# A change to a kernel

A Trainium2 kernel in raw Bass. Each change is traced through the code before it is run; then its result is given, and at the end why.

## The inputs

The reference program's inputs, by name, type and shape:

~~~text
x: float32 [4, 2048, 512]
ctx_768: float32 [4, 77, 384]
g_xattn: float32 [1]
g_ffn: float32 [1]
L0_xattn_Wq: float32 [512, 512]
L0_xattn_Wk: float32 [384, 512]
L0_xattn_Wv: float32 [384, 512]
L0_xattn_Wo: float32 [512, 512]
L0_xattn_bo: float32 [512]
L0_ffn_w_gate: float32 [2048, 512]
L0_ffn_w_up: float32 [2048, 512]
L0_ffn_w_down: float32 [512, 2048]
~~~

## The kernel

This version passes the check below. Parts that the changes do not touch are left out, as marked.

~~~python
from contextlib import ExitStack
import concourse.bass as bass
from concourse import mybir
ALU = mybir.AluOpType
ACT = mybir.ActivationFunctionType
AX = mybir.AxisListType.X
F32 = mybir.dt.float32
F32R = mybir.dt.float32r
BF16 = mybir.dt.bfloat16
P = 128
BATCH, SEQ, DIM = 4, 2048, 512
KEYS, CTX = 77, 384
HEADS, HEAD = 8, 64
INNER = HEADS * HEAD
FFN = 2048
TILES = BATCH * SEQ // P
# ... lines 17 to 20 left out
DC = DIM // P
CC = CTX // P
HP = HEADS // 2
PAIR_KEYS = 2 * KEYS
ALL_KEYS = HEADS * KEYS
HALF_KEYS = ALL_KEYS // 2
KC = -(-ALL_KEYS // P)
LAST_ROWS = ALL_KEYS - (KC - 1) * P
PROBS = KC * P
FC = FFN // P
HALF = FFN // 2
WEIGHT = DC * FFN
PIECES = 4
PIECE = WEIGHT // PIECES
SCALE = float(HEAD) ** -0.5
# ... lines 36 to 39 left out
def multiply_scores(nc, s_ps, x_high, x_low, a_sb, c):
    for x_part, parts in ((x_high, (0, 1)), (x_low, (0,))):
        for a in parts:
            for n in range(2):
                last = nc.tensor.matmul(s_ps[:, n, 0:HALF_KEYS], x_part[:, c, :],
                                        a_sb[:, a, c, n * HALF_KEYS:(n + 1) * HALF_KEYS],
                                        start=(c == 0 and x_part is x_high and a == 0),
                                        stop=(c == DC - 1 and x_part is x_low))
    return last
class Kept:
    pass
def gated_block(nc, x_tok, x_feat, ctx_t, wk, wv, wq_t, wo, bo, gates, wg_t, wu_t, wd_t, out, a_scr, v_scr):
    with ExitStack() as keep:
        def sb(name, shape, dt):
            return keep.enter_context(nc.sbuf_tensor(name, shape, dt))
        kept = Kept()
        kept.ident_f = sb("ident_f", [P, P], F32)
        kept.neg_half = sb("neg_half", [P, 1], F32)
        kept.w_gate = sb("w_gate", [P, DC, FFN], BF16)
        kept.w_up = sb("w_up", [P, DC, FFN], BF16)
        kept.w_down = sb("w_down", [P, FC, DIM], BF16)
        kept.hidden_unit = sb("hidden_unit", [P, 1], F32)
        kept.down_unit = sb("down_unit", [P, 1], F32)
        kept.down_inv = sb("down_inv", [P, 1], F32)
        kept.a_raw = sb("a_raw", [P, DC, ALL_KEYS], F32)
        kept.v_raw = sb("v_raw", [P, KC, DIM], F32)
        kept.xf_sb = sb("xf_sb", [P, 2, DC, P], F32)
        kept.staged = sb("staged", [P, WEIGHT], F32)
        with nc.sbuf_tensor("staged_up", [P, WEIGHT], F32) as kept.staged_up:
            pass
        kept.a_sb = sb("a_sb", [P, 2, DC, ALL_KEYS], F32R)
        kept.xf_high = sb("xf_high", [P, 2, DC, P], F32R)
        kept.xf_low = sb("xf_low", [P, 2, DC, P], F32R)
        kept.x_sb = sb("x_sb", [P, 2, DIM], F32)
        sb("staged_up_rest", [P, WEIGHT - 2 * DC * ALL_KEYS - 4 * DC * P - 2 * DIM], F32)
        kept.s_ps = keep.enter_context(nc.psum_tensor("s_ps", [P, 2, 512], F32))
        kept.x_loaded = [keep.enter_context(nc.semaphore(f"x_loaded{n}")) for n in range(2)]
        kept.xf_loaded = [keep.enter_context(nc.semaphore(f"xf_loaded{n}")) for n in range(2)]
        kept.a_high_done = keep.enter_context(nc.semaphore("a_high_done"))
        kept.a_split_done = keep.enter_context(nc.semaphore("a_split_done"))
        kept.xf_high_done = keep.enter_context(nc.semaphore("xf_high_done"))
        kept.xf_low_done = keep.enter_context(nc.semaphore("xf_low_done"))
        kept.scores_done = keep.enter_context(nc.semaphore("scores_done"))
        prepare(nc, x_tok, x_feat, ctx_t, wk, wv, wq_t, wo, bo, gates, wg_t, wu_t, wd_t, a_scr, v_scr, kept)
        run_tiles(nc, x_tok, x_feat, out, a_scr, v_scr, kept)
def prepare(nc, x_tok, x_feat, ctx_t, wk, wv, wq_t, wo, bo, gates, wg_t, wu_t, wd_t, a_scr, v_scr, kept):
# ... lines 86 to 92 left out
    with ExitStack() as ctx:
        def sb(name, shape, dt):
            return ctx.enter_context(nc.sbuf_tensor(name, shape, dt))
        def sem(name):
            return ctx.enter_context(nc.semaphore(name))
        ctx_sb = sb("ctx_sb", [P, CC, BATCH * KEYS], F32)
        wkv_sb = sb("wkv_sb", [P, 2, CC, INNER], F32)
        wq_sb = sb("wq_sb", [P, HP, DIM], F32)
        wo_sb = sb("wo_sb", [P, HP, DIM], F32)
        wq_sum = sb("wq_sum", [P, HP], F32)
        wq_mean = sb("wq_mean", [P, HP], F32)
        k_pairs = sb("k_pairs", [P, HP, BATCH, PAIR_KEYS], F32)
        v_t = sb("v_t", [P, HP, BATCH * KEYS], F32)
        v_pairs = sb("v_pairs", [P, HP, ALL_KEYS], F32)
        A_RING = DC
        a_out = sb("a_out", [P, A_RING, ALL_KEYS], F32)
        V_OUT_RING = 2 * CC * INNER // DIM
        v_out = wkv_sb[:, :, :, :].rearrange("p w c n -> p (w c) n")
        bo_sb = sb("bo_sb", [1, DIM], F32)
        ones = sb("ones", [P, P], F32)
        gate_row = sb("gate_row", [1, 2], F32)
        gate_tanh = sb("gate_tanh", [P, 2], F32)
        part_sums = sb("part_sums", [P, 3, WEIGHT // 512], F32)
        row_sums = sb("row_sums", [P, 3], F32)
        unit = sb("unit", [P, 3], F32)
        inv_unit = sb("inv_unit", [P, 3], F32)
        gate_q = sb("gate_q", [P, 1], F32)
# ... lines 120 to 125 stand in the diff
        v_ps = ctx.enter_context(nc.psum_tensor("v_ps", [P, 4, 512], F32))
        value_banks = [v_ps[:, q, 0:BATCH * KEYS] for q in range(HP)]
        misc_ps = v_ps[:, 3, :]
        V_RING = 3
        ctx_loaded, wk_loaded, wv_loaded = sem("ctx_loaded"), sem("wk_loaded"), sem("wv_loaded")
        q_loaded, wo_loaded = sem("q_loaded"), sem("wo_loaded")
        gates_loaded, bo_loaded = sem("gates_loaded"), sem("bo_loaded")
        weight_loaded = [[sem(f"weight_loaded{m}_{p}") for p in range(PIECES)] for m in range(3)]
        ones_ready, zeros_ready = sem("ones_ready"), sem("zeros_ready")
        ident_zeroed, ident_ready = sem("ident_zeroed"), sem("ident_ready")
        k_done, v_done = sem("k_done"), sem("v_done")
        k_taken, v_taken, v_placed = sem("k_taken"), sem("v_taken"), sem("v_placed")
        wq_summed, wq_meaned, wq_centred = sem("wq_summed"), sem("wq_meaned"), sem("wq_centred")
        gates_spread, tanh_done, bo_scaled = sem("gates_spread"), sem("tanh_done"), sem("bo_scaled")
        a_done, a_taken = sem("a_done"), sem("a_taken")
        vo_done, vo_taken = sem("vo_done"), sem("vo_taken")
        a_stored = [sem(f"a_stored{s}") for s in range(A_RING)]
        v_stored = [sem(f"v_stored{s}") for s in range(V_OUT_RING)]
# ... lines 144 to 149 stand in the diff
            return P if c < KC - 1 else LAST_ROWS
        def chunk_pairs(c):
            return range(c * P // PAIR_KEYS, (c * P + chunk_rows(c) - 1) // PAIR_KEYS + 1)
        def piece(m, p):
            return (staged, staged_up)[m % 2][:, PIECE * p:PIECE * (p + 1)]
        with nc.Block() as block:
            @block.sync
            def _(sp):
                sp.dma_start(ctx_sb[:, :, :], ctx_t).then_inc(ctx_loaded, 16)
                sp.dma_start(wkv_sb[:, 0, :, :], wk).then_inc(wk_loaded, 16)
                sp.dma_start(wkv_sb[:, 1, :, :], wv).then_inc(wv_loaded, 16)
                sp.dma_start(wq_sb[:, :, :], wq_t).then_inc(q_loaded, 16)
                sp.dma_start(wo_sb[:, :, :], wo).then_inc(wo_loaded, 16)
                for m, w in enumerate((wg_t, wu_t)):
                    for p in range(PIECES):
                        sp.dma_start(piece(m, p), w[:, PIECE * p:PIECE * (p + 1)]).then_inc(weight_loaded[m][p], 16)
                for n in range(2):
                    sp.dma_start(xf_sb[:, n, :, :], x_feat[n]).then_inc(xf_loaded[n], 16)
                sp.wait_ge(bo_scaled, 1)
                sp.dma_start(v_raw[LAST_ROWS:LAST_ROWS + 1, KC - 1, :], bo_sb[:, :]).then_inc(bo_stored, 16)
                for b in range(1, BATCH):
                    sp.dma_start(v_scr[b, LAST_ROWS:LAST_ROWS + 1, KC - 1, :], bo_sb[:, :]).then_inc(bo_stored, 16)
                for b in range(1, BATCH):
                    if b == BATCH - 1:
                        sp.wait_ge(weight_done, 2 * PIECES)
                        for n in range(2):
                            sp.dma_start(x_sb[:, n, :], x_tok[n]).then_inc(x_loaded[n], 16)
                    for c in range(DC):
                        n = b * DC + c
                        sp.wait_ge(a_taken, n + 1)
                        sp.dma_start(a_scr[b, :, c, :], a_out[:, n % A_RING, :]).then_inc(a_stored[n % A_RING], 16)
                    for c in range(KC):
                        n = b * KC + c
                        rows = chunk_rows(c)
                        sp.wait_ge(vo_taken, n + 1)
                        sp.dma_start(v_scr[b, 0:rows, c, :], v_out[0:rows, n % V_OUT_RING, :]).then_inc(v_stored[n % V_OUT_RING], 16)
                sp.wait_ge(bo_stored, 16 * BATCH)
                for s in range(A_RING):
                    sp.wait_ge(a_stored[(DC + s) % A_RING], 16 * len(range(DC, BATCH * DC)[s::A_RING]))
                for s in range(V_OUT_RING):
                    sp.wait_ge(v_stored[(KC + s) % V_OUT_RING], 16 * len(range(KC, BATCH * KC)[s::V_OUT_RING]))
            @block.gpsimd
            def _(pool):
                nc.gpsimd.memset(ones[:, :], 1.0).then_inc(ones_ready, 1)
                nc.gpsimd.memset(k_pairs[:, :, :, :], 0.0).then_inc(zeros_ready, 1)
                nc.gpsimd.memset(v_pairs[:, :, :], 0.0).then_inc(zeros_ready, 1)
                nc.gpsimd.memset(neg_half[:, :], -0.5)
                nc.gpsimd.memset(ident_f[:, :], 0.0).then_inc(ident_zeroed, 1)
# ... lines 198 to 203 stand in the diff
                                            ALU.subtract).then_inc(xf_low_done, 1)
            @block.tensor
            def _(pe):
                def project(banks, w, done):
                    for q in range(HP):
                        for c in range(CC):
                            last = nc.tensor.matmul(banks[q], wkv_sb[:, w, c, P * q:P * (q + 1)], ctx_sb[:, c, :],
                                                    start=(c == 0), stop=(c == CC - 1))
                    last.then_inc(done, 1)
                def fold_keys(b):
                    for c in range(DC):
                        n = b * DC + c
                        if n >= 2:
                            pe.wait_ge(a_taken, n - 1)
                        for q in range(HP):
                            col = (q % 2) * PAIR_KEYS
                            last = nc.tensor.matmul(fold_ps[n % 2][:, q // 2, col:col + PAIR_KEYS], wq_sb[:, q, P * c:P * (c + 1)],
                                                    k_pairs[:, q, b, :], start=True, stop=True)
                        last.then_inc(a_done, 1)
                def fold_values(b, chunks):
                    pe.wait_ge(v_placed, b + 1)
                    for c in chunks:
                        n = b * KC + c
# ... lines 227 to 229 left out
                        for q in pairs:
                            last = nc.tensor.matmul(v_ps[0:rows, n % V_RING, :], v_pairs[:, q, P * c:P * c + rows],
                                                    wo_sb[:, q, :], start=(q == pairs[0]), stop=(q == pairs[-1]))
                        last.then_inc(vo_done, 1)
                def total(m):
                    pe.wait_ge(rows_summed, m + 1)
                    nc.tensor.matmul(misc_ps[:, 4 + m:5 + m], ones[:, :], row_sums[:, m:m + 1],
# ... lines 237 to 247 left out
                pe.wait_ge(v_taken, 1)
# ... lines 249 to 251 left out
                fold_values(0, range(KC - 1))
                total(0)
                fold_values(0, range(KC - 1, KC))
# ... lines 255 to 257 left out
                fold_values(1, range(2, KC))
                fold_keys(2)
                fold_values(2, range(KC))
                fold_keys(3)
                total(2)
                fold_values(3, range(KC))
                pe.wait_ge(xf_low_done, 1)
                pe.wait_ge(a_taken, BATCH * DC)
                for c in range(DC):
                    pe.wait_ge(a_split_done, c + 1)
                    last = multiply_scores(nc, s_ps, xf_high[:, 0, :, :], xf_low[:, 0, :, :], a_sb, c)
                last.then_inc(scores_done, 1)
            @block.scalar
            def _(act):
                def take_keys(b, c):
                    n = b * DC + c
                    act.wait_ge(a_done, n + 1)
                    if b == 0:
                        there = a_raw[:, c, :]
                    else:
                        there = a_out[:, n % A_RING, :]
                        if n >= DC + A_RING:
                            act.wait_ge(a_stored[n % A_RING], 16 * ((n - DC) // A_RING))
                    nc.scalar.activation(there.rearrange("p (s n) -> p s n", s=2),
                                         fold_ps[n % 2][:, :, 0:HALF_KEYS], ACT.Copy).then_inc(a_taken, 1)
                def take_values(b, c):
                    n = b * KC + c
                    rows = chunk_rows(c)
                    act.wait_ge(vo_done, n + 1)
                    if b == 0:
                        there = v_raw[0:rows, c, :]
                    else:
                        there = v_out[0:rows, n % V_OUT_RING, :]
                        if n >= KC + V_OUT_RING:
                            act.wait_ge(v_stored[n % V_OUT_RING], 16 * ((n - KC) // V_OUT_RING))
                    nc.scalar.activation(there, v_ps[0:rows, n % V_RING, :], ACT.Copy,
                                         scale=gate_tanh[0:rows, 0:1]).then_inc(vo_taken, 1)
                def scale_weight(m, p):
                    act.wait_ge(inv_done, m + 1)
                    nc.scalar.activation(piece(m, p), piece(m, p), ACT.Copy,
                                         scale=inv_unit[:, m:m + 1]).then_inc(weight_scaled, 1)
# ... lines 299 to 304 stand in the diff
                act.wait_ge(k_done, 1)
                for q in range(HP):
                    for h in range(2):
                        rows = slice(HEAD * h, HEAD * (h + 1))
                        last = nc.scalar.activation(
                            k_pairs[rows, q, :, KEYS * h:KEYS * (h + 1)],
                            key_banks[q][rows, :].rearrange("p (b j) -> p b j", b=BATCH), ACT.Copy, scale=SCALE)
                last.then_inc(k_taken, 1)
                act.wait_ge(v_done, 1)
                for q in range(HP):
                    last = nc.scalar.activation(v_t[:, q, :], v_ps[:, q, 0:BATCH * KEYS], ACT.Copy)
                last.then_inc(v_taken, 1)
                for c in range(DC):
                    take_keys(0, c)
                act.wait_ge(gates_spread, 1)
                nc.scalar.activation(gate_tanh[:, :], misc_ps[:, 0:2], ACT.Tanh).then_inc(tanh_done, 1)
                act.wait_ge(tanh_done, 1)
                act.wait_ge(bo_loaded, 16)
                nc.scalar.activation(bo_sb[:, :], bo_sb[:, :], ACT.Copy, scale=gate_tanh[0:1, 0:1]).then_inc(bo_scaled, 1)
                take_values(0, 0)
                take_values(0, 1)
                take_values(0, 2)
                scale_weight(0, 0)
                take_values(0, 3)
                take_values(0, 4)
                scale_weight(0, 1)
                take_keys(1, 0)
                take_keys(1, 1)
                scale_weight(0, 2)
                load_down(0)
                take_keys(1, 2)
                take_keys(1, 3)
                scale_weight(0, 3)
                load_down(1)
                take_values(1, 0)
                take_values(1, 1)
                scale_weight(1, 0)
                load_down(2)
                take_values(1, 2)
                take_values(1, 3)
                scale_weight(1, 1)
                load_down(3)
                take_values(1, 4)
                take_keys(2, 0)
                scale_weight(1, 2)
                take_keys(2, 1)
# ... lines 351 to 359 stand in the diff
                    act.wait_ge(xf_loaded[n], 16)
                    nc.scalar.activation(xf_high[:, n, :, :], xf_sb[:, n, :, :], ACT.Copy).then_inc(xf_high_done, 1)
                take_values(3, 0)
                for c in range(DC):
                    nc.scalar.activation(a_sb[:, 0, c, :], a_raw[:, c, :], ACT.Copy).then_inc(a_high_done, 1)
# ... lines 365 to 379 stand in the diff
                    nc.vector.tensor_reduce(part_sums[:, m, parts * p:parts * (p + 1)],
                                            piece(m, p).rearrange("p (s n) -> p s n", s=parts),
                                            axis=AX, op=ALU.add, apply_absolute_value=True).then_inc(parts_summed, 1)
# ... lines 383 to 388 stand in the diff
                                            ALU.mult, ALU.max).then_inc(unit_done, 1)
                    dve.wait_ge(unit_done, m + 1)
                    nc.vector.reciprocal(inv_unit[:, m:m + 1], unit[:, m:m + 1]).then_inc(inv_done, 1)
                def ternary(m, p, w):
                    n = PIECES * m + p
                    dve.wait_ge(weight_scaled, n + 1)
                    nc.vector.tensor_scalar(piece(m, p), piece(m, p), 1.0, -1.0, ALU.min, ALU.max).then_inc(weight_clipped, 1)
# ... lines 396 to 401 stand in the diff
                nc.vector.tensor_scalar(wq_mean[:, :], wq_sum[:, :], 1.0 / DIM, None, ALU.mult).then_inc(wq_meaned, 1)
                dve.wait_ge(wq_meaned, 1)
                for q in range(HP):
# ... lines 405 to 413 stand in the diff
                measure(1, 0)
# ... lines 415 to 421 stand in the diff
                sum_rows(1)
                ternary(0, 2, w_gate)
# ... lines 424 to 439 stand in the diff
                nc.vector.tensor_scalar(down_q[:, :], unit[:, 2:3], 1.0 / QMAX, None, ALU.mult).then_inc(units_step, 1)
                dve.wait_ge(inv_done, 3)
                dve.wait_ge(units_step, 3)
                nc.vector.tensor_tensor(gate_sq[:, :], gate_q[:, :], gate_q[:, :], ALU.mult).then_inc(units_step, 1)
                dve.wait_ge(units_step, 4)
                nc.vector.tensor_tensor(hidden_unit[:, :], gate_sq[:, :], up_q[:, :], ALU.mult)
                nc.vector.tensor_copy(down_inv[:, :], inv_unit[:, 2:3])
                dve.wait_ge(tanh_done, 1)
                nc.vector.tensor_tensor(down_unit[:, :], down_q[:, :], gate_tanh[:, 1:2], ALU.mult)
                for c in range(DC):
                    dve.wait_ge(a_high_done, c + 1)
                    nc.vector.tensor_tensor(a_sb[:, 1, c, :], a_raw[:, c, :], a_sb[:, 0, c, :].bitcast(F32),
                                            ALU.subtract).then_inc(a_split_done, 1)
def run_tiles(nc, x_tok, x_feat, out, a_scr, v_scr, kept):
    ident_f, neg_half = kept.ident_f, kept.neg_half
    w_gate, w_up, w_down, staged = kept.w_gate, kept.w_up, kept.w_down, kept.staged
    hidden_unit, down_unit, down_inv = kept.hidden_unit, kept.down_unit, kept.down_inv
    a_raw, v_raw, a_sb, x_sb, xf_sb, xf_high, xf_low = (kept.a_raw, kept.v_raw, kept.a_sb, kept.x_sb, kept.xf_sb,
                                                        kept.xf_high, kept.xf_low)
    s_ps, x_loaded, xf_loaded = kept.s_ps, kept.x_loaded, kept.xf_loaded
# ... lines 460 to 464 left out
    with ExitStack() as ctx:
        def sb(name, shape, dt):
            return ctx.enter_context(nc.sbuf_tensor(name, shape, dt))
        def sem(name):
            return ctx.enter_context(nc.semaphore(name))
        v_sb = sb("v_sb", [P, 2, KC, DIM], F32R)
# ... lines 471 to 495 left out
        xq_t = sb("xq_t", [P, 2, DC, P], BF16)
# ... lines 497 to 509 left out
        gu_ps = ctx.enter_context(nc.psum_tensor("gu_ps", [P, 2, 2, 512], F32))
        o_ps = ctx.enter_context(nc.psum_tensor("o_ps", [P, 512], F32))
        y_ps = ctx.enter_context(nc.psum_tensor("y_ps", [P, 512], F32))
        scores = s_ps[:, :, 0:HALF_KEYS].rearrange("p s (h j) -> p s h j", j=KEYS)
# ... lines 514 to 516 left out
        v_parts = ((slice(0, P), slice(0, KC - 1)), (slice(0, LAST_ROWS + 1), slice(KC - 1, KC)))
        probs_used = probs[:, 0:ALL_KEYS]
        probs_by_half = probs_used.rearrange("p (s h j) -> p s h j", s=2, j=KEYS)
        probs_by_head = probs_used.rearrange("p (h j) -> p h j", j=KEYS)
# ... lines 521 to 547 left out
        class Step:
# ... lines 549 to 577 left out
            def has(self, d):
                return not self.fixed or 0 <= QUAD * self.k + self.o + d < TILES
# ... lines 580 to 595 left out
        def steps_by_batch(eng, step, values, split_keys, split_values):
            first_steps(eng, step)
            with eng.Fori(1, BATCH) as b:
# ... lines 599 to 614 left out
        with nc.Block() as block:
            @block.sync
            def _(sp):
                def load_folded(b):
                    sp.wait_ge(a_split_done, DC * b)
                    sp.dma_start(a_raw[:, :, :], a_scr[b]).then_inc(a_loaded, 16)
                    sp.wait_ge(v_split_done, KC * b)
                    sp.dma_start(v_raw[:, 0:KC - 1, :], v_scr[b, :, 0:KC - 1, :]).then_inc(v_loaded, 16)
                    sp.dma_start(v_raw[0:LAST_ROWS + 1, KC - 1, :], v_scr[b, 0:LAST_ROWS + 1, KC - 1, :]).then_inc(v_loaded, 16)
# ... lines 624 to 638 left out
                def step(s):
                    if s.has(-2):
# ... lines 641 to 643 left out
                    if s.has(-1):
                        turn_hidden(s, -1, 0)
                        turn_hidden(s, -1, 1)
                    if s.has(4):
                        wait(sp, xf_low_done, s.through(2))
                        load_xf(s, 4)
                    if s.has(3):
                        wait(sp, x1_done, s.through(1))
                        load_x(s, 3)
                    if s.has(1):
# ... lines 654 to 661 left out
                with sp.Fori(1, BATCH - 1) as b:
# ... lines 663 to 673 left out
            def _(pool):
# ... lines 675 to 679 left out
                def split_keys(b):
                    pool.wait_ge(a_high_done, DC * b + DC)
                    nc.gpsimd.tensor_tensor(a_sb[:, 1, :, :], a_raw[:, :, :], a_sb[:, 0, :, :].bitcast(F32),
                                            ALU.subtract).then_inc(a_split_done, DC)
                def split_values(b):
                    pool.wait_ge(v_high_done, KC * b + KC)
                    for rows, c in v_parts:
                        nc.gpsimd.tensor_tensor(v_sb[rows, 1, c, :], v_raw[rows, c, :], v_sb[rows, 0, c, :].bitcast(F32),
                                                ALU.subtract).then_inc(v_split_done, c.stop - c.start)
                def root(ready, s, d, rstd, var_eps, done):
                    wait(pool, ready, s.through(d))
                    nc.gpsimd.tensor_tensor(rstd[:, :], var_eps[:, :], neg_half[:, :], ALU.pow).then_inc(done, 1)
                def normalise(s, d):
                    wait(pool, inv_done, s.through(d))
                    inv = prob_inv[:, :].rearrange("p (h u) -> p h u", u=1).to_broadcast([P, HEADS, KEYS])
                    nc.gpsimd.tensor_tensor(probs_by_head, probs_by_head, inv, ALU.mult).then_inc(probs_ready, 1)
                def step(s):
                    if s.has(2):
                        root(var1_ready, s, 2, rstd1, var_eps1, rstd1_done)
                    if s.has(3):
                        low_part(s, 3)
                    if s.has(1):
                        root(var2_ready, s, 1, rstd2, var_eps2, rstd2_done)
                    if s.has(2):
# ... lines 704 to 711 stand in the diff
                def high_part(s, d):
                    wait(act, xf_loaded[s.par(d)], s.loads(d))
                    wait(act, scores_done, s.before(d - 1))
                    nc.scalar.activation(xf_high[:, s.par(d), :, :], xf_sb[:, s.par(d), :, :], ACT.Copy).then_inc(xf_high_done, 1)
                def split_keys(b):
                    act.wait_ge(a_loaded, 16 * b)
                    act.wait_ge(scores_done, TILES_PER_BATCH * b)
                    nc.scalar.activation(a_sb[:, 0, :, :], a_raw[:, :, :], ACT.Copy).then_inc(a_high_done, DC)
                def split_values(b):
                    wait(act, v_loaded, 32 * b)
                    wait(act, attn_done, TILES_PER_BATCH * b)
                    for rows, c in v_parts:
                        nc.scalar.activation(v_sb[rows, 0, c, :], v_raw[rows, c, :], ACT.Copy).then_inc(v_high_done, c.stop - c.start)
                def scale_down(p):
                    cols = slice(PIECE * p, PIECE * (p + 1))
                    nc.scalar.activation(staged[:, cols], staged[:, cols], ACT.Copy, scale=down_inv[:, 0:1]).then_inc(weight_scaled, 1)
                def exponentials(s, d):
                    wait(act, rstd1_done, s.through(d))
                    wait(act, shifted, s.through(d))
                    nc.scalar.activation(probs_used, probs_used, ACT.Exp, scale=rstd1[:, 0:1]).then_inc(exp_done, 1)
# ... lines 732 to 744 left out
                def mark_hidden(s, d):
                    wait(act, h_scale_done, s.through(d))
                    wait(act, hq_done[0], s.before(d))
                    if s.opens(-d):
                        wait(act, weight_done, PIECES)
# ... lines 750 to 762 left out
                def step(s):
                    if s.has(1):
                        probs_high(s, 1)
                    if s.has(-1):
                        mark_hidden(s, -1)
                    if s.has(0):
                        relu_half(s, 0)
                        square_half(s, 0)
                    if s.has(-1):
                        unmark_hidden(s, -1)
                    if s.has(3):
# ... lines 774 to 777 left out
                    if s.has(1):
                        mark_input(s, 1)
                    if s.has(0):
                        relu_half(s, 1)
                    if s.has(2):
                        exponentials(s, 2)
                    if s.has(0):
# ... lines 785 to 792 left out
            def _(pe):
                def make_scores(s, d):
                    wait(pe, xf_low_done, s.through(d))
                    wait(pe, pt_low_done, s.before(d))
                    wait(pe, a_split_done, s.batch_chunks(d, DC))
                    for c in range(DC):
                        last = multiply_scores(nc, s_ps, xf_high[:, s.par(d), :, :], xf_low[:, s.par(d), :, :], a_sb, c)
                    last.then_inc(scores_done, 1)
                def transpose_probs(s, d):
                    wait(pe, probs_ready, s.through(d))
                    for c in range(KC):
                        cols = P if c < KC - 1 else LAST_ROWS + 1
                        last = nc.tensor.transpose(pt_ps[0:cols, P * c:P * (c + 1)], probs[:, P * c:P * c + cols], ident_f[:, :])
                    last.then_inc(pt_done, 1)
                def attend(s, d):
                    wait(pe, pt_low_done, s.through(d))
                    wait(pe, x1_done, s.before(d))
                    wait(pe, v_split_done, s.batch_chunks(d, KC))
                    for c in range(KC):
                        rows = P if c < KC - 1 else LAST_ROWS + 1
                        for pt, v in ((pt_high, 0), (pt_high, 1), (pt_low, 0)):
                            last = nc.tensor.matmul(o_ps[:, :], pt[0:rows, P * c:P * (c + 1)], v_sb[0:rows, v, c, :],
                                                    start=(c == 0 and pt is pt_high and v == 0),
                                                    stop=(c == KC - 1 and pt is pt_low))
                    last.then_inc(attn_done, 1)
                def gate_up(s, n):
                    if n == 0:
                        wait(pe, xq_turned, s.turns(0))
                    wait(pe, hidden_done[1 - n], s.count(n))
                    for m, w, done in ((0, w_gate, gate_done), (1, w_up, up_done)):
                        for q in range(2):
                            cols = slice(HALF * n + 512 * q, HALF * n + 512 * (q + 1))
                            for c in range(DC):
                                last = nc.tensor.matmul(gu_ps[:, m, q, :], xq_t[:, s.par(0), c, :], w[:, c, cols],
                                                        start=(c == 0), stop=(c == DC - 1))
                        last.then_inc(done[n], 1)
                def down(s, d):
                    if s.opens(-d):
                        wait(pe, weight_done, PIECES)
                    wait(pe, y_done, s.before(d))
                    for c in range(FC):
                        for n in range(2):
                            if c == n * FC // 2:
                                wait(pe, hq_turned[n], s.turns(d))
                        last = nc.tensor.matmul(y_ps[:, :], hq_t[:, c, :], w_down[:, c, :],
                                                start=(c == 0), stop=(c == FC - 1))
                    last.then_inc(down_done, 1)
                def step(s):
                    if s.has(1):
# ... lines 842 to 854 stand in the diff
            def _(dve):
                def aggregate(mean_var, stats, stats_done, s, d, aggr_done):
                    dve.wait_ge(ones_placed, 1)
                    wait(dve, stats_done, s.through(d))
                    nc.vector.bn_aggr(mean_var[:, :], stats[:, :]).then_inc(aggr_done, 1)
                    wait(dve, aggr_done, s.through(d))
                def input_stats(s, d):
                    wait(dve, x_loaded[s.par(d)], s.loads(d))
                    nc.vector.bn_stats(stats1[:, :], x_sb[:, s.par(d), :]).then_inc(stats1_done, 1)
                    aggregate(mean_var1, stats1, stats1_done, s, d, aggr1_done)
                    nc.vector.tensor_scalar(var_eps1[:, :], mean_var1[:, 1:2], EPS, None, ALU.add).then_inc(var1_ready, 1)
                def top_scores(s, d):
                    wait(dve, scores_done, s.through(d))
                    nc.vector.tensor_reduce(score_max[:, :].rearrange("p (s h) -> p s h", s=2), scores,
                                            axis=AX, op=ALU.max).then_inc(max_done, 1)
                def shift_scores(s, d):
                    wait(dve, max_done, s.through(d))
                    wait(dve, pt_done, s.before(d))
                    top = score_max[:, :].rearrange("p (s h u) -> p s h u", s=2, u=1).to_broadcast([P, 2, HEADS // 2, KEYS])
                    nc.vector.tensor_tensor(probs_by_half, scores, top, ALU.subtract).then_inc(shifted, 1)
                def sum_probs(s, d):
                    wait(dve, exp_done, s.through(d))
                    nc.vector.tensor_reduce(prob_sum[:, :], probs_by_head, axis=AX, op=ALU.add).then_inc(sums_done, 1)
# ... lines 878 to 883 left out
                def hidden_half(s, n):
# ... lines 885 to 888 left out
                    nc.vector.tensor_tensor(hidden[:, cols], relu_sq, up_ps, ALU.mult).then_inc(hidden_done[n], 1)
                def top_half(s, n):
                    cols = slice(HALF * n, HALF * (n + 1))
                    wait(dve, hidden_done[n], s.through(0))
                    nc.vector.tensor_reduce(half_max[:, n:n + 1], hidden[:, cols], axis=AX, op=ALU.max,
                                            apply_absolute_value=True).then_inc(half_max_done, 1)
                def hidden_scales(s):
                    unit = hidden_scale[:, s.par(0):s.par(0) + 1]
                    wait(dve, half_max_done, 2 * s.through(0))
                    nc.vector.tensor_reduce(h_max[:, :], half_max[:, :], axis=AX, op=ALU.max).then_inc(h_max_done, 1)
                    wait(dve, h_max_done, s.through(0))
                    wait(dve, hidden_scale_done, s.through(0))
                    nc.vector.tensor_scalar(h_top[:, :], h_max[:, :], unit, EPS, ALU.mult, ALU.max).then_inc(h_top_done, 1)
# ... lines 902 to 904 left out
                    nc.vector.tensor_scalar(h_scale[:, :], h_inv[:, :], unit, QMAX, ALU.mult, ALU.mult).then_inc(h_scale_done, 1)
                    nc.vector.tensor_tensor(y_scale[:, s.par(0):s.par(0) + 1], h_top[:, :], down_unit[:, :],
                                            ALU.mult).then_inc(y_scale_done, 1)
                def add_attention(s, d):
# ... lines 909 to 911 left out
                    nc.vector.tensor_tensor(here, x_sb[:, s.par(d), :], o_ps[:, :], ALU.add).then_inc(x1_done, 1)
# ... lines 913 to 917 left out
                    nc.vector.tensor_scalar(var_eps2[:, :], mean_var2[:, 1:2], EPS, None, ALU.add).then_inc(var2_ready, 1)
                def input_scale(s, d):
                    wait(dve, centred_done, s.through(d))
                    nc.vector.tensor_reduce(x_max[:, :], centred[:, :], axis=AX, op=ALU.max,
# ... lines 922 to 927 left out
                    nc.vector.tensor_scalar(x_scale[:, :], x_inv[:, :], QMAX, None, ALU.mult).then_inc(x_scale_done, 1)
                def hidden_unit_scale(s, d):
                    wait(dve, rstd2_done, s.through(d))
                    nc.vector.tensor_tensor(x_top_n[:, :], x_top[:, :], rstd2[:, :], ALU.mult).then_inc(top_n_done, 1)
                    wait(dve, top_n_done, s.through(d))
                    nc.vector.tensor_tensor(x_top_sq[:, :], x_top_n[:, :], x_top_n[:, :], ALU.mult).then_inc(top_sq_done, 1)
                    wait(dve, top_sq_done, s.through(d))
                    nc.vector.tensor_scalar(hidden_scale[:, s.par(d):s.par(d) + 1], x_top_sq[:, :], x_top_n[:, 0:1],
                                            hidden_unit[:, 0:1], ALU.mult, ALU.mult).then_inc(hidden_scale_done, 1)
                def unmark_hidden(s, d):
                    wait(dve, h_marked_done[0], s.through(d))
                    wait(dve, hq_turned[0], s.turns_before(d))
                    nc.vector.tensor_scalar(hq[:, 0:HALF], h_marked[:, 0:HALF], -ROUND, None, ALU.add).then_inc(hq_done[0], 1)
                def unmark_input(s, d):
                    wait(dve, x_marked_done, s.through(d))
                    wait(dve, xq_turned, s.turns_before(d))
                    nc.vector.tensor_scalar(xq[:, :], x_marked[:, :], -ROUND, None, ALU.add).then_inc(xq_done, 1)
                def finish(s, d):
# ... lines 946 to 948 left out
                    nc.vector.scalar_tensor_tensor(y_sb[:, s.par(d), :], y_ps[:, :], y_scale[:, s.par(d):s.par(d) + 1],
                                                   x1[:, s.ring(d), :], ALU.mult, ALU.add).then_inc(y_done, 1)
                def ternary_down(p):
                    cols = slice(PIECE * p, PIECE * (p + 1))
# ... lines 953 to 955 left out
                    nc.vector.tensor_scalar(w_down[:, :, :].rearrange("p c n -> p (c n)")[:, cols], staged[:, cols],
                                            ROUND, -ROUND, ALU.add, ALU.add).then_inc(weight_done, 1)
                def step(s):
                    if s.opens(-1):
                        ternary_down(0)
                    if s.has(1):
                        probs_low(s, 1)
                    if s.has(-2):
                        finish(s, -2)
                    if s.has(2):
                        input_stats(s, 2)
                    if s.has(-1):
# ... lines 968 to 973 left out
                    if s.has(0):
                        hidden_half(s, 0)
                    if s.has(1):
                        add_attention(s, 1)
                        input_scale(s, 1)
                    if s.has(2):
                        top_scores(s, 2)
                    if s.has(1):
                        unmark_input(s, 1)
                    if s.has(2):
                        shift_scores(s, 2)
                    if s.has(0):
                        top_half(s, 0)
                    if s.has(1):
                        hidden_unit_scale(s, 1)
                    if s.has(2):
                        sum_probs(s, 2)
                    if s.has(0):
# ... lines 992 to 1000 left out
def kernel(x, ctx_768, g_xattn, g_ffn, L0_xattn_Wq, L0_xattn_Wk, L0_xattn_Wv, L0_xattn_Wo, L0_xattn_bo,
# ... lines 1002 to 1009 left out
    arrays = {
        "x_tok": np.ascontiguousarray(tiles),
        "x_feat": np.ascontiguousarray(tiles.reshape(TILES, P, DC, P).transpose(0, 3, 2, 1)),
        "ctx_t": rows(np.asarray(ctx_768).reshape(BATCH * KEYS, CTX).T),
# ... lines 1014 to 1026 left out
    args.append(nc.dram_tensor("a_scr", [BATCH, P, DC, ALL_KEYS], F32, kind="Internal").ap())
    args.append(nc.dram_tensor("v_scr", [BATCH, P, KC, DIM], F32, kind="Internal").ap())
    gated_block(nc, *args)
    r = run_bass_kernel_spmd(nc, [{f"in_{n}": a for n, a in arrays.items()}], core_ids=[0])
    return np.asarray(r.results[0]["y"]).reshape(BATCH, SEQ, DIM)
~~~

## The check

Each version is built for the chip and then run in the instruction-level simulator with its race detector on. The run must end, and the outputs must be finite and agree with the reference within bounds. A version can fail by a data race, a semaphore race, a deadlock, NaN or inf, wrong values, a read of memory that it has not written, or a refusal by the build. The simulator fills memory that was never written with NaN and refuses most reads of bytes that still belong to an earlier tile.

## Change 1, to the kernel above

~~~diff
--- before.py
+++ after.py
@@ -120,6 +120,8 @@
         up_q = sb("up_q", [P, 1], F32)
         gate_sq = sb("gate_sq", [P, 1], F32)
         down_q = sb("down_q", [P, 1], F32)
+        head_mask = sb("head_mask", [P, 2], F32)
+        down_abs = kept.w_down[:, :, :].rearrange("p c n -> p (c n)")
         k_ps = ctx.enter_context(nc.psum_tensor("k_ps", [P, 2, 512], F32))
         fold_ps = (s_ps, k_ps)
         key_banks = [fold_ps[q // 2][:, q % 2, 0:BATCH * KEYS] for q in range(HP)]
@@ -144,6 +146,8 @@
         bo_stored = sem("bo_stored")
         rows_summed, total_done, unit_done, inv_done = sem("rows_summed"), sem("total_done"), sem("unit_done"), sem("inv_done")
         parts_summed, weight_scaled = sem("parts_summed"), sem("weight_scaled")
+        down_measured = sem("down_measured")
+        head_ready = sem("head_ready")
         weight_clipped, weight_done = sem("weight_clipped"), sem("weight_done")
         units_step = sem("units_step")
         def chunk_rows(c):
@@ -198,6 +202,18 @@
                 pool.wait_ge(ident_zeroed, 1)
                 nc.gpsimd.affine_select(out=ident_f[:, :], in_=ident_f[:, :], compare_op=ALU.not_equal, fill=1.0, base=0,
                                         pattern=[[-1, P]], channel_multiplier=1).then_inc(ident_ready, 1)
+                pool.wait_ge(zeros_ready, 2)
+                pool.wait_ge(head_ready, 1)
+                pool.wait_ge(v_taken, 1)
+                own = head_mask[:, :].rearrange("p (h u) -> p h u", u=1).to_broadcast([P, 2, KEYS])
+                for b in range(BATCH):
+                    if b >= 1:
+                        pool.wait_ge(vo_done, KC * b)
+                    for q in range(HP):
+                        both = v_t[:, q, KEYS * b:KEYS * (b + 1)].rearrange("p (u j) -> p u j", u=1).to_broadcast([P, 2, KEYS])
+                        there = v_pairs[:, q, PAIR_KEYS * q:PAIR_KEYS * (q + 1)].rearrange("p (h j) -> p h j", h=2)
+                        last = nc.gpsimd.tensor_tensor(there, both, own, ALU.mult)
+                    last.then_inc(v_placed, 1)
                 for n in range(2):
                     pool.wait_ge(xf_high_done, n + 1)
                     nc.gpsimd.tensor_tensor(xf_low[:, n, :, :], xf_sb[:, n, :, :], xf_high[:, n, :, :].bitcast(F32),
@@ -299,6 +315,10 @@
                 def load_down(p):
                     act.wait_ge(weight_done, p + 1)
                     act.dma_start(piece(2, p), wd_t[:, PIECE * p:PIECE * (p + 1)]).then_inc(weight_loaded[2][p], 16)
+                def measure_down(p):
+                    act.wait_ge(weight_loaded[2][p], 16)
+                    nc.scalar.activation(down_abs[:, PIECE * p:PIECE * (p + 1)], piece(2, p), ACT.Abs,
+                                         accum_out=part_sums[:, 2, p:p + 1]).then_inc(down_measured, 1)
                 act.dma_start(gate_row[:, :], gates).then_inc(gates_loaded, 16)
                 act.dma_start(bo_sb[:, :], bo).then_inc(bo_loaded, 16)
                 act.wait_ge(zeros_ready, 2)
@@ -351,9 +371,17 @@
                 take_keys(2, 2)
                 scale_weight(1, 3)
                 take_keys(2, 3)
-                for c in range(KC):
-                    take_values(2, c)
-                for c in range(DC):
+                measure_down(0)
+                take_values(2, 0)
+                take_values(2, 1)
+                measure_down(1)
+                take_values(2, 2)
+                take_values(2, 3)
+                measure_down(2)
+                take_values(2, 4)
+                take_keys(3, 0)
+                measure_down(3)
+                for c in range(1, DC):
                     take_keys(3, c)
                 act.wait_ge(weight_done, 2 * PIECES)
                 for n in range(2):
@@ -365,15 +393,6 @@
                     take_values(3, c + 1)
             @block.vector
             def _(dve):
-                def place_values(b):
-                    if b >= 1:
-                        dve.wait_ge(vo_done, KC * b)
-                    for q in range(HP):
-                        for h in range(2):
-                            at = PAIR_KEYS * q + KEYS * h
-                            last = nc.vector.tensor_copy(v_pairs[HEAD * h:HEAD * (h + 1), q, at:at + KEYS],
-                                                         v_t[HEAD * h:HEAD * (h + 1), q, KEYS * b:KEYS * (b + 1)])
-                    last.then_inc(v_placed, 1)
                 def measure(m, p):
                     parts = PIECE // 512
                     dve.wait_ge(weight_loaded[m][p], 16)
@@ -383,6 +402,9 @@
                 def sum_rows(m):
                     dve.wait_ge(parts_summed, PIECES * (m + 1))
                     nc.vector.tensor_reduce(row_sums[:, m:m + 1], part_sums[:, m, :], axis=AX, op=ALU.add).then_inc(rows_summed, 1)
+                def sum_down_rows():
+                    dve.wait_ge(down_measured, PIECES)
+                    nc.vector.tensor_reduce(row_sums[:, 2:3], part_sums[:, 2, 0:PIECES], axis=AX, op=ALU.add).then_inc(rows_summed, 1)
                 def find_unit(m):
                     dve.wait_ge(total_done, m + 1)
                     nc.vector.tensor_scalar(unit[:, m:m + 1], misc_ps[:, 4 + m:5 + m], 1.0 / (DIM * FFN), EPS,
@@ -396,6 +418,10 @@
                     dve.wait_ge(weight_clipped, n + 1)
                     nc.vector.tensor_scalar(w.rearrange("p c n -> p (c n)")[:, PIECE * p:PIECE * (p + 1)], piece(m, p),
                                             ROUND, -ROUND, ALU.add, ALU.add).then_inc(weight_done, 1)
+                for h in range(2):
+                    nc.vector.memset(head_mask[HEAD * h:HEAD * (h + 1), h:h + 1], 1.0)
+                    last = nc.vector.memset(head_mask[HEAD * h:HEAD * (h + 1), 1 - h:2 - h], 0.0)
+                last.then_inc(head_ready, 1)
                 dve.wait_ge(q_loaded, 16)
                 nc.vector.tensor_reduce(wq_sum[:, :], wq_sb[:, :, :], axis=AX, op=ALU.add).then_inc(wq_summed, 1)
                 dve.wait_ge(wq_summed, 1)
@@ -405,9 +431,6 @@
                     last = nc.vector.tensor_scalar(wq_sb[:, q, :], wq_sb[:, q, :], wq_mean[:, q:q + 1], None, ALU.subtract)
                 last.then_inc(wq_centred, 1)
                 measure(0, 0)
-                dve.wait_ge(zeros_ready, 2)
-                dve.wait_ge(v_taken, 1)
-                place_values(0)
                 for p in range(1, PIECES):
                     measure(0, p)
                 sum_rows(0)
@@ -415,7 +438,6 @@
                 find_unit(0)
                 measure(1, 1)
                 ternary(0, 0, w_gate)
-                place_values(1)
                 measure(1, 2)
                 ternary(0, 1, w_gate)
                 measure(1, 3)
@@ -424,16 +446,10 @@
                 find_unit(1)
                 ternary(0, 3, w_gate)
                 ternary(1, 0, w_up)
-                measure(2, 0)
                 ternary(1, 1, w_up)
-                place_values(2)
-                measure(2, 1)
                 ternary(1, 2, w_up)
-                measure(2, 2)
                 ternary(1, 3, w_up)
-                measure(2, 3)
-                sum_rows(2)
-                place_values(3)
+                sum_down_rows()
                 find_unit(2)
                 nc.vector.tensor_scalar(gate_q[:, :], unit[:, 0:1], 1.0 / QMAX, None, ALU.mult).then_inc(units_step, 1)
                 nc.vector.tensor_scalar(up_q[:, :], unit[:, 1:2], 1.0 / QMAX, None, ALU.mult).then_inc(units_step, 1)
@@ -704,8 +720,8 @@
                         normalise(s, 2)
                 start = Step(pool, 0, 0)
                 root(var1_ready, start, 0, rstd1, var_eps1, rstd1_done)
+                normalise(start, 0)
                 split_values(0)
-                normalise(start, 0)
                 steps_by_batch(pool, step, (2, 3, 4), split_keys, split_values)
             @block.scalar
             def _(act):
@@ -842,13 +858,15 @@
                         transpose_probs(s, 1)
                     if s.has(0):
                         gate_up(s, 0)
+                    if s.has(1):
+                        attend(s, 1)
                     if s.has(2):
                         make_scores(s, 2)
-                    if s.has(1):
-                        attend(s, 1)
+                    if s.has(-1) and not s.has(1):
+                        down(s, -1)
                     if s.has(0):
                         gate_up(s, 1)
-                    if s.has(-1):
+                    if s.has(-1) and s.has(1):
                         down(s, -1)
                 steps(pe, step, (-1, 0, 1, 2, 3))
             @block.vector
~~~

### Trace

**Step 1. The hunks in order.**
- H1: new SBUF `head_mask` [P, 2] F32; `down_abs` is a flat BF16 view of `kept.w_down`.
- H2: new semaphores `down_measured`, `head_ready`.
- H3: GpSimd takes over the placing of values: reads `v_t` and `head_mask`, writes `v_pairs`; waits `zeros_ready`, `head_ready`, `v_taken`, `vo_done`; increments `v_placed`.
- H4: `measure_down` on ScalarE: Abs of `piece(2, p)` into `down_abs`, `accum_out` into `part_sums[:, 2, p]`.
- H5: four `measure_down` calls interleaved with `take_values(2, ·)` and `take_keys(3, ·)`.
- H6: VectorE `place_values` removed.
- H7: `sum_down_rows` reduces `part_sums[:, 2, 0:4]` into `row_sums[:, 2:3]`.
- H8: four VectorE memsets of `head_mask`, then `head_ready`.
- H9 to H11: VectorE loses `zeros_ready`, `v_taken` and `vo_done` waits, and the `measure(2, ·)` and `sum_rows(2)` calls.
- H12: in `run_tiles`, `normalise(start, 0)` moves ahead of `split_values(0)`.
- H13: TensorE order: `attend` before `make_scores`; `down` before `gate_up(s, 1)` in steps without tile +1.

**Step 2. `head_mask` (H1, H8).** For h = 0: rows 0:64, column 0 gets 1, column 1 gets 0. For h = 1: rows 64:128, column 1 gets 1, column 0 gets 0. All four cells per half are written once, and the writes are disjoint. The increment rides on the last memset. The Trainium skill, "PSUM — Partial Sum Buffer", states that the VectorE queue is strict FIFO; `k_taken` covers eight activations in the same form. GpSimd reads only after `pool.wait_ge(head_ready, 1)`.

**Step 3. Placing values on GpSimd (H3).** For q = 0 the output is columns 0:154, for q = 3 columns 462:616 = `ALL_KEYS`. The value is `v_t[row, q, 77b + j] * head_mask[row, h]`: the copy where the row belongs to head h, and zero elsewhere, which the old memset supplied. `v_t` is written on all 128 rows before `v_taken`, so no NaN meets a zero. All operands are SBUF. Does the product overwrite the memset of `v_pairs` unordered? `pool.wait_ge(zeros_ready, 2)` closes it. Does b = 1 overwrite what TensorE still reads? `vo_done >= 5` means all five chunks of `fold_values(0)` are done; b = 3 waits 15. TensorE waits `v_placed >= b + 1`, and the four products of one b write disjoint columns.

**Step 4. Cycles through `v_placed`.** GpSimd b needs `vo_done = 5b`, which TensorE yields before it waits `v_placed >= b + 1`. The `xf_low` work stands after the loop, and TensorE waits `xf_low_done` only after `fold_values(3)`. No cycle forms.

**Step 5. `measure_down` (H4, H5).** `WEIGHT` = 8192, `PIECE` = 2048; `down_abs` has 16 × 512 = 8192 columns, so p = 3 ends at 8192. The read of `staged` follows `weight_loaded[2][p] >= 16`; `load_down(0..3)` are all issued earlier on ScalarE. The four accumulator columns 0 to 3 lie inside 16 and are the only ones `sum_down_rows` reads, after `down_measured >= 4`. The Trainium skill, "ScalarE activation tables: per-element evaluation and per-set limits", states that the accumulator adds the fp32 results, so the BF16 output does not round the sum. Whether the builder accepts a BF16 output beside an F32 `accum_out`, and how it resets the accumulator, the Trainium skill does not say. The scratch in `w_down` is overwritten by `ternary_down` in the next block, on VectorE, which has already passed `down_measured >= 4`.

**Step 6. Cycle through `total(2)`.** ScalarE's `measure_down(3)` follows `take_keys(3, 0)`, which needs `a_done >= 13`. TensorE's `fold_keys(3)`: n = 12 waits `a_taken >= 11`, n = 13 waits 12, n = 14 waits 13 (from `take_keys(3, 0)`), n = 15 waits 14, from `take_keys(3, 1)`, after `measure_down(3)`, which waits only on a DMA. Then `total(2)` waits `rows_summed >= 3`, given by `sum_down_rows` as the third increment. The chain resolves.

**Step 7. Waits that left VectorE.** `place_values(b)` carried `vo_done >= 5b`; with them went `zeros_ready` and `v_taken`. What else did they order? `find_unit(m)` reads `misc_ps[:, 4 + m]`, bank 3 of `v_ps`. Among the other users of bank 3: ScalarE's `v_t` copy (q = 3), ScalarE's Tanh read of `misc_ps[:, 0:2]`, and the `total` matmuls. `fold_values` uses `n % 3`, banks 0 to 2.
- `find_unit(0)` follows `total(0)`, issued after `fold_values(0, range(4))`, which needs `v_placed >= 1` and so `v_taken`. Chunk n = 3 reuses bank 0; its wait on `vo_taken` is in lines 227 to 229, left out, and `take_values(0, 0)` follows the Tanh. `place_values(0)` never ordered the Tanh, so the diff removes nothing there.
- `total(1)` writes bank 3 after `rows_summed >= 2`; `sum_rows(1)` follows `find_unit(0)` and its `unit_done` wait. Likewise `total(2)` after `sum_down_rows`, which follows `find_unit(1)`. These close both bank pairs.

**Step 8. `staged` reuse.** `load_down(p)` waits `weight_done >= p + 1`, unchanged. `scale_down` in `run_tiles` rewrites `staged` on ScalarE after `measure_down`; `down_inv`, which it reads, descends from `down_measured >= 4`.

**Step 9. `normalise` before `split_values(0)` (H12).** `normalise` waits `inv_done`, from `sum_probs` after `exponentials`; its printed chain does not involve `v_split_done`. The two touch `probs` against `v_sb` and `v_raw`, disjoint. ScalarE's `split_values` waits no GpSimd signal. The prologues of the other engines are left out.

**Step 10. `attend` before `make_scores` (H13).** `attend(s, 1)` waits `pt_low_done` through tile +1, `x1_done` before it, `v_split_done`. `probs_low(s, 1)` opens VectorE's step, fed by `probs_high(s, 1)` at the head of ScalarE's step; neither needs `scores_done` of tile +2. Does `make_scores` still wait for the transposed probabilities? `pt_ps` appears to share storage with `s_ps` (its definition is left out); `wait(pe, pt_low_done, s.before(d))` stays inside `make_scores`. At a batch edge `make_scores` needs `a_split_done`, which needs `scores_done >= TILES_PER_BATCH * b`, from the previous step's `make_scores`; `split_values` needs `attn_done`, now earlier. VectorE's order, `add_attention` then `top_scores`, matches the new TensorE order.

**Step 11. Early `down` in the last steps.** With tile +1 absent and tile 0 present, `down(s, -1)` precedes `gate_up(s, 1)`. `down` waits `y_done` (from `finish(s, -2)`, early on VectorE) and `hq_turned[0..1]`, from SP's `turn_hidden(s, -1, ·)`. Those need `mark_hidden` and `unmark_hidden` of tile -1; on ScalarE the unmark follows `relu_half(s, 0)`, needing only `gate_up(s, 0)`; on VectorE it comes before `hidden_half(s, 0)`. None needs `gate_up(s, 1)`. Where `s.has(-1)` holds the two conditions are complementary, so `down` runs once in each step that has tile -1; inside loops `has` is true and the late form runs. `y_ps` and `gu_ps` are separate banks.

**Step 12. Weighing.** No printed line shows a fault. The riskiest new access is GpSimd's rewrite of `v_pairs` under TensorE's reads, closed by `pool.wait_ge(vo_done, KC * b)`; next is the builder's handling of `accum_out` with a BF16 output. The forecast is that the version passes.

Verdict before the run: it passes the check (chance of passing: 70 in 100).

### Result

The version passed the check. It also gave the right result on a Trainium2 chip.

## Why change 1 passed

A near version failed with a data race:

~~~text
RaceCondition: Serialization hazard (Pool instruction with Q7 core 4 reading SBUF partitions 64-79 then Pool instruction with Q7 core 0 reading SBUF partitions 64-79): the earlier instruction is Pool instruction #11 and engine Pool is only synchronized with Pool instructions through #9 when the current instruction issues; two Q7 cores both reading, or both writing, the same 16 SBUF partitions at the same time can corrupt data and hang the Pool engine (seen on trn2 hardware). Make the Pool engine wait for the earlier instruction's completion before it issues the current one.
Earlier instruction:
[cut]
~~~

From that version to this one (the hunks that bear on the fault; one other is left out):

~~~diff
--- before.py
+++ after.py
@@ -121,4 +121,5 @@
         gate_sq = sb("gate_sq", [P, 1], F32)
         down_q = sb("down_q", [P, 1], F32)
+        head_mask = sb("head_mask", [P, 2], F32)
         down_abs = kept.w_down[:, :, :].rearrange("p c n -> p (c n)")
         k_ps = ctx.enter_context(nc.psum_tensor("k_ps", [P, 2, 512], F32))
@@ -202,13 +204,14 @@
                                         pattern=[[-1, P]], channel_multiplier=1).then_inc(ident_ready, 1)
                 pool.wait_ge(zeros_ready, 2)
+                pool.wait_ge(head_ready, 1)
                 pool.wait_ge(v_taken, 1)
+                own = head_mask[:, :].rearrange("p (h u) -> p h u", u=1).to_broadcast([P, 2, KEYS])
                 for b in range(BATCH):
                     if b >= 1:
                         pool.wait_ge(vo_done, KC * b)
                     for q in range(HP):
-                        for h in range(2):
-                            at = PAIR_KEYS * q + KEYS * h
-                            last = nc.gpsimd.tensor_copy(v_pairs[HEAD * h:HEAD * (h + 1), q, at:at + KEYS],
-                                                         v_t[HEAD * h:HEAD * (h + 1), q, KEYS * b:KEYS * (b + 1)])
+                        both = v_t[:, q, KEYS * b:KEYS * (b + 1)].rearrange("p (u j) -> p u j", u=1).to_broadcast([P, 2, KEYS])
+                        there = v_pairs[:, q, PAIR_KEYS * q:PAIR_KEYS * (q + 1)].rearrange("p (h j) -> p h j", h=2)
+                        last = nc.gpsimd.tensor_tensor(there, both, own, ALU.mult)
                     last.then_inc(v_placed, 1)
                 for n in range(2):
@@ -416,4 +419,8 @@
                     nc.vector.tensor_scalar(w.rearrange("p c n -> p (c n)")[:, PIECE * p:PIECE * (p + 1)], piece(m, p),
                                             ROUND, -ROUND, ALU.add, ALU.add).then_inc(weight_done, 1)
+                for h in range(2):
+                    nc.vector.memset(head_mask[HEAD * h:HEAD * (h + 1), h:h + 1], 1.0)
+                    last = nc.vector.memset(head_mask[HEAD * h:HEAD * (h + 1), 1 - h:2 - h], 0.0)
+                last.then_inc(head_ready, 1)
                 dve.wait_ge(q_loaded, 16)
                 nc.vector.tensor_reduce(wq_sum[:, :], wq_sb[:, :, :], axis=AX, op=ALU.add).then_inc(wq_summed, 1)
~~~

The easiest place to break was the move of `place_values` from VectorE to GpSimd. The near version kept VectorE's half-partition copies, `nc.gpsimd.tensor_copy(v_pairs[HEAD * h:HEAD * (h + 1), ...], v_t[HEAD * h:HEAD * (h + 1), ...])`, issued back to back.

In a Pool instruction the Q7 cores count from the operand's start partition. The h = 1 copy starts at partition 64, so core 0 reads partitions 64-79. The message names an earlier Pool instruction, #11, in which core 4 reads 64-79, which means an operand starting at partition 0. The text naming #11 is cut. The h = 0 copy covers only partitions 0-63, so it is not #11; the one printed Pool instruction before the first h = 1 copy that reads partitions 64-79 is `affine_select` on `ident_f[:, :]`, and Pool has no wait on `ident_ready`.

The rule comes from the message: two cores reading, or writing, the same 16 partitions at once can corrupt data and hang Pool. The Trainium skill, "GPSIMD Engine Reference", says consecutive Pool instructions are no barrier between cores, but it describes only a read after another core's write.

The passing line `nc.gpsimd.tensor_tensor(there, both, own, ALU.mult)` takes `v_t[:, ...]`, `v_pairs[:, ...]` and `head_mask[:, :]` over all 128 partitions, so each core keeps the same 16 partitions across the products and the full-width Pool instructions around them. The half-range writes that build the mask run on VectorE, ordered by `pool.wait_ge(head_ready, 1)`. In the original kernel the same copies were VectorE instructions, outside this hazard.

The trace in hindsight. The trace missed the deciding point: step 3 checked values, columns and waits, and never asked which Q7 core serves which partitions in neighbouring Pool instructions. Its waits and counts hold on recount (154 to 616 columns, `vo_done` 5 to 15; step 6's `a_taken` 11 to 14). One phrase is false: step 2's "four cells per half" should be two blocks per half, four in all; its conclusion stands. Steps 7, 9, 10 and 11 rested partly on left-out lines, and step 10 guessed that `pt_ps` shares `s_ps`. The result settles step 5's doubt: the build accepted a BF16 output with an F32 `accum_out`, and the chip run gave right values.

To carry over. When work on partition halves moves from VectorE to GpSimd, check the start partition of every operand against those of all earlier Pool instructions that no Pool wait or explicit drain covers, not just the one before. Different starts can put two cores on the same 16 partitions; where both read or both write them, this needs a wait or an explicit drain between the two instructions, or operands that avoid it, such as full 128-partition operands with a mask.
